# A change to a kernel

A Trainium2 kernel in raw Bass. Each change is traced through the code before it is run; then its result is given, and at the end why.

## The inputs

From the reference program:

~~~python
kernel_name = 'mk_xattn_ffn_d1_seqx_r8_7ddd89'
~~~

The reference program's inputs, by name, type and shape:

~~~text
x: float32 [64, 64, 256]
ctx_1024: float32 [64, 64, 128]
L0_xattn_Wq: float32 [256, 256]
L0_xattn_bq: float32 [256]
L0_xattn_Wk: float32 [128, 256]
L0_xattn_bk: float32 [256]
L0_xattn_Wv: float32 [128, 256]
L0_xattn_bv: float32 [256]
L0_xattn_Wkv_dca: float32 [128, 512]
L0_xattn_bkv_dca: float32 [512]
L0_xattn_qn_w: float32 [16]
L0_xattn_qn_b: float32 [16]
L0_xattn_kn_w: float32 [16]
L0_xattn_kn_b: float32 [16]
L0_xattn_kn_dca_w: float32 [16]
L0_xattn_kn_dca_b: float32 [16]
L0_xattn_Wo: float32 [256, 256]
L0_xattn_bo: float32 [256]
L0_ffn_router_weight: float32 [16, 256]
L0_ffn_e_bias: float32 [16]
L0_ffn_w_up: float32 [16, 256, 128]
L0_ffn_w_down: float32 [16, 128, 256]
L0_ffn_shared_up: float32 [256, 512]
L0_ffn_shared_down: float32 [512, 256]
~~~

## The kernel

This version passes the check below. Parts that the changes do not touch are left out, as marked.

~~~python
from contextlib import ExitStack
import concourse.bass as bass
from concourse import mybir
F32 = mybir.dt.float32
I32 = mybir.dt.int32
ALU = mybir.AluOpType
ACT = mybir.ActivationFunctionType
AX = mybir.AxisListType
P = 128
NB, SQ, D = 64, 64, 256
SK, KD = 64, 128
DCA = 16
SM = SK - DCA
# ... lines 14 to 18 left out
E, MI, SI = 16, 128, 512
NG, GSZ = 4, 4
PAIRS = NB // 2
GROUPS = PAIRS // 2
SETS = H // 4
# ... lines 24 to 40 stand in the diff
        self.eng, self.sem, self.per, self.n = eng, sem, per_step, 0
        self.base = step * per_step
    def done(self, ins):
        self.n += 1
        ins.then_inc(self.sem, 1)
        return self.n
    def need(self, k):
        self.eng.wait_ge(self.sem, self.base + k)
    def need_alone(self, k):
        self.wait_alone(self.eng, self.sem, self.base + k)
    def link(self, ins):
        self.need(self.done(ins))
    def end(self):
        assert self.n == self.per, (self.n, self.per)
def xattn_moe(nc, x, ctx, Wq, bq, Wk, bk, Wv, bv, Wkvd, bkvd, qn_w, qn_b, kn_w, kn_b, kd_w, kd_b, Wo, bo,
              router, e_bias, w_up, w_down, sh_up, sh_down, out):
    stack = ExitStack()
    with stack:
        def sb(name, shape, dt=F32):
            return stack.enter_context(nc.sbuf_tensor(name, shape, dt))
        def sem(name):
            return stack.enter_context(nc.semaphore(name))
        bank = [stack.enter_context(nc.psum_tensor(f"bank{i}", [P, 512], F32)) for i in range(4, 8)]
        score_ps = stack.enter_context(nc.psum_tensor("score_ps", [P, 2 * 512], F32))
        probsT_ps = stack.enter_context(nc.psum_tensor("probsT_ps", [P, 2, 512], F32))
        bank = [score_ps[:, 0:512], score_ps[:, 512:1024], probsT_ps[:, 0, :], probsT_ps[:, 1, :]] + \
# ... lines 67 to 74 stand in the diff
        zeros = sb("zeros", [P, D])
        half = sb("half", [P, 2])
# ... lines 77 to 88 left out
        ebias_sb = sb("ebias_sb", [P, E])
# ... lines 90 to 97 left out
        X2 = sb("X2", [P, PAIRS, D])
        XN2 = sb("XN2", [P, PAIRS, D])
# ... lines 100 to 105 stand in the diff
        x_in = sbl("x_in", [P, 2, D])
        y_in = sbl("y_in", [P, 2, KD])
# ... lines 108 to 138 left out
        kv_d = XN2[:, 0:4 * DT, :].rearrange("p (n c) d -> p n (c d)", c=2)
        sq_d = XN2[:, 4 * DT:6 * DT, :]
        kn_d = XN2[:, 6 * DT:8 * DT, :].rearrange("p (t c) d -> p t (c d)", c=2)
        loop_stack.close()
        up_sb = sb("up_sb", [P, E, KC, MI])
# ... lines 144 to 180 stand in the diff
        s_w = sem("projection_weights_loaded")
        s_wo = sem("output_weights_loaded")
        s_w1 = sem("shared_weights_loaded")
        s_w2 = sem("ffn_weights_loaded")
        s_zero = sem("slots_zeroed")
# ... lines 186 to 235 left out
        s_l = sem("logits_stored")
        s_stx = sem("xn2_stored")
        s_stT = sem("xn2T_stored")
# ... lines 239 to 248 left out
        s_iota = sem("tile_numbers_ready")
        s_xTc = [sem(f"xT_chunk_loaded{j}") for j in range(2)]
        s_u_ps = sem("shared_up_in_psum")
        s_r = sem("shared_relu_ready")
        s_hid = sem("shared_hidden_ready")
        s_d_ps = sem("shared_down_in_psum")
        s_x3 = sem("shared_added")
        s_ex = sem("router_exp_ready")
        s_oh = sem("experts_chosen")
        s_cnt_ps = sem("ranks_in_psum")
        s_cnt = sem("ranks_copied")
# ... lines 260 to 266 stand in the diff
        s_h_ps = sem("expert_up_in_psum")
# ... lines 268 to 273 left out
        s_ys = [sem(f"expert_out_stored{h}") for h in range(2)]
        s_gidx = sem("gather_indices_ready")
        s_g = [sem(f"rows_gathered{h}") for h in range(2)]
        s_gc = sem("combine_chain")
        s_res = sem("result_ready")
        s_out = [sem(f"result_stored{h}") for h in range(2)]
        x_rows = x.rearrange("b s d -> (b s) d")
        out_rows = out.rearrange("b s d -> (b s) d")
# ... lines 282 to 301 left out
        def wait_alone(eng, sem_, value):
            eng.wait_ge(sem_, value)
            eng.sem_inc(s_alone, 1)
        Chain.wait_alone = staticmethod(wait_alone)
# ... lines 306 to 309 left out
        def since(g, n):
            return not isinstance(g, int) or g >= n
# ... lines 312 to 318 left out
        def expert_loop(eng, step):
            step(0)
            with eng.Fori(1, STEPS - 1) as i:
                step(i)
            step(STEPS - 1)
# ... lines 324 to 330 left out
        def _(sp):
# ... lines 332 to 364 left out
            sp.dma_start(bo_sb[:, :], all_rows(bo)).then_inc(s_wo, 16)
            for k in range(KC):
                sp.dma_start(wo_sb[:, k, :], Wo[k * P:(k + 1) * P, :]).then_inc(s_wo, 16)
            sp.dma_start(ebias_sb[:, :], all_rows(e_bias)).then_inc(s_wo, 16)
            def store_dca():
                sp.wait_ge(d_kv, 2 * DT)
                values = kv_d[:, :, D:].rearrange("p (t b) n -> p b t n", b=2)
# ... lines 372 to 375 left out
            def replicate_v(g):
# ... lines 377 to 379 left out
                for c in range(2):
                    for u in range(2):
                        sp.dma_start(v_rep[64 * c:64 * c + SM, u, :].rearrange("p (b n) -> p b n", b=2),
                                     kv_sb[u * SM:(u + 1) * SM, :, D:]).then_inc(s_v, 16)
                        sp.dma_start(v_rep[64 * c + SM:64 * c + SK, u, :],
                                     vd_dram[bass.ds(2 * DCA * g + DCA * u, DCA), :]).then_inc(s_v, 16)
            def store_xn2(g):
                sp.wait_ge(s_xn2, g + 1)
                sp.dma_start(XN2[:, bass.ds(2 * g, 2), :], xn2[:, :, :]).then_inc(s_stx, 16)
            def store_xn2T(g):
                sp.wait_ge(s_x2T, g + 1)
                for k in range(KC):
                    sp.dma_start(xn2T_dram[k, :, bass.ds(256 * g, 256)],
# ... lines 393 to 400 stand in the diff
                if active(i + 3):
# ... lines 402 to 408 left out
                if isinstance(i, int) and i == GROUPS:
                    sp.wait_ge(s_stT, 32 * (GROUPS - 2))
                    load_chunks(0)
            def load_chunks(i):
                for j in range(2):
                    sp.dma_start(xT_ch[:, j, :, :],
                                 xn2T_dram[:, :, bass.ds(SCH * 2 * i + SCH * j, SCH)].rearrange("k p n -> p k n"))\
                        .then_inc(s_xTc[j], 16)
            store_dca()
            load_y(1)
            load_x(1)
# ... lines 420 to 458 stand in the diff
            pool.memset(zeros[:, :], 0.0).then_inc(s_const, 1)
# ... lines 460 to 464 left out
            pool.affine_select(out=ident[:, :], in_=ident[:, :], compare_op=ALU.not_equal, fill=1.0, base=0,
                               pattern=[[-1, P]], channel_multiplier=1).then_inc(s_const, 1)
            pool.affine_select(out=tri[:, :], in_=zeros[:, 0:P], compare_op=ALU.is_gt, fill=-1.0, base=0,
                               pattern=[[1, P]], channel_multiplier=-1).then_inc(s_const, 1)
            pool.affine_select(out=half[:, :], in_=ones[:, 0:2], compare_op=ALU.is_ge, fill=0.0, base=0,
                               pattern=[[-64, 2]], channel_multiplier=1).then_inc(s_const, 1)
            pool.affine_select(out=quad[:, :], in_=ones[:, 0:4], compare_op=ALU.is_ge, fill=0.0, base=0,
                               pattern=[[-32, 4]], channel_multiplier=1).then_inc(s_const, 1)
            pool.wait_ge(s_const, 10)
            pool.affine_select(out=half[:, :], in_=half[:, :], compare_op=ALU.is_ge, fill=0.0, base=63,
# ... lines 475 to 480 stand in the diff
                                   bo_sb[:, :].unsqueeze(1).to_broadcast([P, 2, D]), ALU.add).then_inc(s_xbo, 1)
            def normalise_q(g):
                pool.wait_ge(s_rstd, g + 1)
                if since(g, 1):
                    pool.wait_ge(s_qT_ps, 2 * g)
                for u in range(2):
                    pool.tensor_tensor(qn[:, u, :].rearrange("p (h s d) -> p h s d", h=H, s=2),
                                       q_sb[:, u, :].rearrange("p (h d) -> p h d", h=H).unsqueeze(2)
                                       .to_broadcast([P, H, 2, HD]),
                                       q_rstd2[:, u, :, :].unsqueeze(3).to_broadcast([P, H, 2, HD]),
                                       ALU.mult).then_inc(s_qn, 1)
# ... lines 492 to 507 left out
            pool.wait_ge(s_wo, 16 * 4)
            pool.wait_ge(d_kv, 2 * DT)
            pool.wait_ge(s_const, N_CONST)
            def step(i):
# ... lines 512 to 517 left out
                if active(i):
                    normalise_probs(i, 0)
# ... lines 520 to 556 stand in the diff
                return act.activation(dst, src, ACT.Copy)
            def copy_yT(g):
                act.wait_ge(s_yT_ps, g + 1)
                if since(g, 1):
# ... lines 561 to 567 left out
            def normalise_x(g):
# ... lines 569 to 571 left out
                for u in range(2):
                    last = act.activation(xn[:, u, :], x_in[:, u, :], ACT.Identity, bias=shift[:, u:u + 1],
                                          scale=rst[:, 1, 64 + u:65 + u])
                last.then_inc(s_xn, 1)
            def normalise_x2(g):
                act.wait_ge(s_shift, g + 5)
                if since(g, 1):
                    act.wait_ge(s_x2T_ps, g)
                    act.wait_ge(s_stx, 16 * g)
                for u in range(2):
                    row = X2[:, bass.ds(2 * g + u, 1), :].rearrange("p a n -> p (a n)")
                    last = act.activation(xn2[:, u, :], row, ACT.Identity, bias=shift[:, 2 + u:3 + u],
                                          scale=rst[:, 1, 66 + u:67 + u])
# ... lines 585 to 613 left out
            def exponent(g, u):
                act.wait_ge(s_sub, 2 * g + (u + 1))
                act.activation(probs[:, u, :, :], probs[:, u, :, :], ACT.Exp, scale=SCALE).then_inc(s_exp, 1)
# ... lines 617 to 625 left out
            def copy_xn2T(g):
                act.wait_ge(s_x2T_ps, g + 1)
                if since(g, 1):
                    act.wait_ge(s_l_ps, g)
                    act.wait_ge(s_stT, 32 * g)
                evac(xn2T[:, :, :, :].rearrange("p k u n -> p u k n"),
                     bank[7].rearrange("p (u k n) -> p u k n", u=2, k=KC)).then_inc(s_x2T, 1)
            def copy_logits(g):
# ... lines 634 to 639 stand in the diff
                if active(i):
# ... lines 641 to 664 left out
                    copy_logits(i - 2)
# ... lines 666 to 671 stand in the diff
            for n in range(2):
# ... lines 673 to 683 left out
            for t in range(DT):
                act.wait_ge(d_kT_ps, t + 1)
                act.activation(kdT[:, 8 * t:8 * t + 8, :, :],
                               dca_bank[t].rearrange("p (s u k) -> p u s k", s=SETS, u=8), ACT.Identity,
                               bias=ln_col[:, 5:6], scale=ln_col[:, 4:5]).then_inc(d_kT, 1)
            squares(0)
            act.dma_start(su_sb[:, :, :], sh_up.rearrange("(k p) n -> p k n", p=P)).then_inc(s_w1, 16)
# ... lines 691 to 702 stand in the diff
                        n = j * NM + m
                        act.wait_ge(s_u_ps, 2 * NM * i + (n + 1))
                        act.activation(relu[:, n % 2, :], bank[m], ACT.Relu).then_inc(s_r, 1)
                        if m == 0 and not is_first(i):
# ... lines 707 to 714 stand in the diff
                act.wait_ge(s_eT_ps, n + 1)
                if since(i, 1):
# ... lines 717 to 730 left out
            def expert_step(i):
                hidden(i, 0)
                hidden(i, 1)
                for h in range(2):
                    copy_actT(i, h)
                    if more_experts(i):
                        copy_tilesT(i + 1, h)
# ... lines 738 to 743 stand in the diff
            pe.wait_ge(d_in, 16 * 16)
# ... lines 745 to 919 left out
            pe.wait_ge(s_wo, 16 * 4)
            main_loop(pe, step)
            pe.wait_ge(s_w1, 32)
            pe.wait_ge(s_l, GROUPS)
            def shared_up(i, j):
                pe.wait_ge(s_xTc[j], 16 * i + 16)
                for m in range(NM):
                    if j or not is_first(i):
                        pe.wait_ge(s_r, 2 * NM * i + (j * NM + m + 1 - NM))
                    for k in range(KC):
                        last = pe.matmul(bank[m], su_sb[:, k, m * P:(m + 1) * P], xT_ch[:, j, k, :],
                                         start=(k == 0), stop=(k == KC - 1))
                    last.then_inc(s_u_ps, 1)
            def shared_down(i, j):
                pe.wait_ge(s_hid, 2 * NM * i + NM * (j + 1))
                if not is_first(i):
                    pe.wait_ge(s_x3, 2 * i - 1 + j)
                for t in range(SCH // P):
                    o = bank[4 + 2 * j + t // 2][:, (t % 2) * D:(t % 2 + 1) * D]
                    for m in range(NM):
# ... lines 940 to 968 stand in the diff
                n = 2 * i + h
                pe.wait_ge(s_xt[h], 16 * i + 16)
                if h or since(i, 1):
                    pe.wait_ge(s_eT, n)
                for j in range(UNROLL):
                    for k in range(KC):
                        last = pe.transpose(bank[2 + j // 2][:, ((j % 2) * KC + k) * P:((j % 2) * KC + k + 1) * P],
                                            xt[:, h, j, k * P:(k + 1) * P], ident[:, :])
# ... lines 977 to 1007 left out
            def expert_step(i):
                offs = [up(i, h) for h in range(2)]
                for h in range(2):
                    actT(i, h)
                    if more_experts(i):
                        tilesT(i + 1, h)
                    down(i, h, offs[h])
            tilesT(0, 0)
# ... lines 1016 to 1023 stand in the diff
                return w.rearrange("p (h d) -> p h d", h=H)
            ch = Chain(dve, s_ch, 31, 0)
            def centre(first, heads):
                means = wmean[:, first:first + len(heads), :]
                for i, w in enumerate(heads):
                    k = ch.done(dve.tensor_reduce(means[:, i, :], w, AX.X, ALU.add))
# ... lines 1030 to 1042 left out
            def ln_var(sem_, g, rows, bn_, mv_, col):
                ch = Chain(dve, sem_, N_LN, g)
# ... lines 1045 to 1202 left out
            for t in range(DT):
                dve.tensor_tensor(kn_d[:, t, :].rearrange("p (h b d) -> p b h d", h=H, b=2),
                                  kv_d[:, 2 * t:2 * t + 2, 0:D].rearrange("p b (h d) -> p b h d", h=H),
                                  rst_d[:, 1, 2 * t * H:2 * (t + 1) * H].rearrange("p (b h) -> p b h", b=2).unsqueeze(3)
                                  .to_broadcast([P, 2, H, HD]), ALU.mult).then_inc(d_kn, 1)
# ... lines 1208 to 1212 left out
            dve.tensor_scalar(q_bias2[:, :], slotm[:, :], ln_col[:, 1:2], None, ALU.mult)
            dve.tensor_scalar(k_w4[:, :], quad[:, :], ln_col[:, 2:3], None, ALU.mult)
            dve.tensor_scalar(k_b4[:, :], quad[:, :], ln_col[:, 3:4], None, ALU.mult).then_inc(s_prep, 1)
            ch.end()
            copy_qkv(0)
# ... lines 1218 to 1260 stand in the diff
                    rows = X2[:, bass.ds(8 * i + (4 * j + 2 * n), 2), :]
# ... lines 1262 to 1318 stand in the diff
                dve.wait_ge(s_er, 2 * i + (h + 1))
                if since(i, 1):
                    dve.wait_ge(s_aT_ps, 2 * i + (h - 1))
                dve.scalar_tensor_tensor(ea[:, h, :], bank[h], 0.0, er[:, h, :], ALU.max, ALU.mult).then_inc(s_ea, 1)
            def expert_out(i, h):
                dve.wait_ge(s_y_ps, 2 * i + (h + 1))
                if since(i, 1):
                    dve.wait_ge(s_ys[h], 16 * i)
                for c in range(2):
                    last = dve.tensor_copy(ey[:, h, 2 * c:2 * c + 2, :],
                                           bank[4 + 2 * h + c].rearrange("p (j d) -> p j d", j=2))
                last.then_inc(s_y, 1)
            def expert_step(i):
                expert_act(i, 0)
# ... lines 1333 to 1361 stand in the diff
        'L0_ffn_e_bias', 'L0_ffn_w_up', 'L0_ffn_w_down', 'L0_ffn_shared_up', 'L0_ffn_shared_down']
# ... lines 1363 to 1377 left out
~~~

## The check

Each version is built for the chip and then run in the instruction-level simulator with its race detector on. The run must end, and the outputs must be finite and agree with the reference within bounds. A version can fail by a data race, a semaphore race, a deadlock, NaN or inf, wrong values, a read of memory that it has not written, or a refusal by the build. The simulator fills memory that was never written with NaN and refuses most reads of bytes that still belong to an earlier tile.

## Change 1, to the kernel above

~~~diff
--- before.py
+++ after.py
@@ -24,17 +24,21 @@
 MR = 2 * SM
 CW = 4 * SK
 HP = H // 2
-SLOT_TILES = 80
+TT = PAIRS // 2
+SLOT_TILES = 48
 N_CONST = 12
 DT = PAIRS // 8
 UNROLL = 4
+GT = 2
 SLOTS = SLOT_TILES * P
 KC = D // P
 SCH = 512
 NCH = NB * SQ // SCH
 NM = SI // P
-STEPS = SLOT_TILES // (2 * UNROLL)
-LAST_SH = NCH // 2 - 1
+HSTEPS = SLOT_TILES // (2 * UNROLL)
+STEPS = 2 * HSTEPS
+GSTEPS = TT // (2 * GT)
+SH_FIRST = NCH // 4
 BIG = 1e30
 class Chain:
     def __init__(self, eng, sem, per_step, step):
@@ -67,8 +71,8 @@
                [b[:, :] for b in bank]
         vd_dram = nc.dram_tensor("vd_dram", [PAIRS * DCA, 2 * D], F32, kind="Internal").ap()
         xn2T_dram = nc.dram_tensor("xn2T_dram", [KC, P, NB * SQ], F32, kind="Internal").ap()
-        slot_x = nc.dram_tensor("slot_x", [SLOTS, D], F32, kind="Internal").ap()
-        slot_y = nc.dram_tensor("slot_y", [SLOTS, D], F32, kind="Internal").ap()
+        slot_x = [nc.dram_tensor(f"slot_x{f}", [SLOTS, D], F32, kind="Internal").ap() for f in range(2)]
+        slot_y = [nc.dram_tensor(f"slot_y{f}", [SLOTS, D], F32, kind="Internal").ap() for f in range(2)]
         ident = sb("ident", [P, P])
         tri = sb("tri", [P, P])
         ones = sb("ones", [P, P])
@@ -100,6 +104,28 @@
         logits = sb("logits", [P, PAIRS, E])
         xT_ch = sb("xT_ch", [P, 2, KC, SCH])
         kdT = sb("kdT", [P, PAIRS, SETS, DCA])
+        sig = sb("sig", [P, PAIRS, E])
+        sel = sb("sel", [P, PAIRS, E])
+        pair_sums = sb("pair_sums", [P, TT * NG, 6])
+        gsum = sb("gsum", [P, TT, NG])
+        gtmp = sb("gtmp", [P, TT, NG])
+        goh = sb("goh", [P, 2, TT, NG])
+        oh = sb("oh", [P, 2, PAIRS, E])
+        etmp = sb("etmp", [P, PAIRS, E])
+        tile_cnt = sb("tile_cnt", [P, PAIRS, E])
+        top = sb("top", [P, TT])
+        gate = sb("gate", [P, 3, PAIRS])
+        slot = sb("slot", [P, 2, PAIRS])
+        slot_i = sb("slot_i", [P, 2, PAIRS], I32)
+        count = sb("count", [P, 6, E])
+        count_i = sb("count_i", [P, 2, E], I32)
+        tile_no = sb("tile_no", [1, SLOT_TILES, 1])
+        past = sb("past", [1, SLOT_TILES, E])
+        eoff = sb("eoff", [1, SLOT_TILES // UNROLL, UNROLL])
+        digit = sb("digit", [1, 1, UNROLL])
+        packed = sb("packed", [1, 2 * HSTEPS])
+        packed_i = sb("packed_i", [1, 2 * STEPS], I32)
+        desc = sb("desc", [P, 1, E])
         loop_stack = ExitStack()
         def sbl(name, shape, dt=F32):
             return loop_stack.enter_context(nc.sbuf_tensor(name, shape, dt))
@@ -144,37 +170,15 @@
         down_sb = sb("down_sb", [P, E, D])
         relu = sb("relu", [P, 2, SCH])
         hid = sb("hid", [P, 2, SI // P, SCH])
-        sig = sb("sig", [P, PAIRS, E])
-        sel = sb("sel", [P, PAIRS, E])
-        pair_sums = sb("pair_sums", [P, PAIRS * NG, 6])
-        gsum = sb("gsum", [P, PAIRS, NG])
-        gtmp = sb("gtmp", [P, PAIRS, NG])
-        goh = sb("goh", [P, 2, PAIRS, NG])
-        oh = sb("oh", [P, 2, PAIRS, E])
-        etmp = sb("etmp", [P, PAIRS, E])
-        tile_cnt = sb("tile_cnt", [P, PAIRS, E])
-        top = sb("top", [P, PAIRS])
-        gate = sb("gate", [P, 3, PAIRS])
-        slot = sb("slot", [P, 2, PAIRS])
-        slot_i = sb("slot_i", [P, 2, PAIRS], I32)
-        count = sb("count", [P, 6, E])
-        count_i = sb("count_i", [P, 2, E], I32)
-        tile_no = sb("tile_no", [1, SLOT_TILES, 1])
-        past = sb("past", [1, SLOT_TILES, E])
-        eoff = sb("eoff", [1, SLOT_TILES // UNROLL, UNROLL])
-        digit = sb("digit", [1, 1, UNROLL])
-        packed = sb("packed", [1, SLOT_TILES // UNROLL])
-        packed_i = sb("packed_i", [1, SLOT_TILES // UNROLL], I32)
-        desc = sb("desc", [P, 1, E])
         er = sb("er", [P, 2, UNROLL * MI])
         ea = sb("ea", [P, 2, UNROLL * MI])
         eaT = sb("eaT", [P, 2, UNROLL * P])
-        gidx = sb("gidx", [P, 2, 2, UNROLL], I32)
+        gidx = sb("gidx", [P, 2, 2, GT], I32)
         xt = XN2[:, 0:2 * UNROLL, :].rearrange("p (h j) d -> p h j d", h=2)
         xtT = XN2[:, 2 * UNROLL:4 * UNROLL, :].rearrange("p (h j) (k n) -> p h j k n", h=2, k=KC)
-        ey = XN2[:, 4 * UNROLL:6 * UNROLL, :].rearrange("p (h j) d -> p h j d", h=2)
-        gath = XN2[:, 0:4 * UNROLL, :].rearrange("p (h k j) d -> p h k j d", h=2, k=2)
-        res = XN2[:, 4 * UNROLL:6 * UNROLL, :].rearrange("p (h j) d -> p h j d", h=2)
+        ey = sb("ey", [P, 2, UNROLL, D])
+        gath = kdT[:, :, :, :].rearrange("p (h k j t) s d -> p h k j (t s d)", h=2, k=2, j=GT)
+        res = sb("res", [P, 2, GT, D])
         s_alone = sem("waits_alone")
         s_wd = sem("dca_weights_loaded")
         s_wl = sem("head_vectors_loaded")
@@ -260,7 +264,7 @@
         s_slot = sem("slots_ready")
         s_eoff = sem("tile_experts_ready")
         s_rt = sem("routing_chain")
-        s_scat = sem("rows_scattered")
+        s_scat = [sem(f"rows_scattered{f}") for f in range(2)]
         s_xt = [sem(f"slot_tiles_loaded{h}") for h in range(2)]
         s_eT_ps = sem("slot_tilesT_in_psum")
         s_eT = sem("slot_tilesT_ready")
@@ -393,8 +397,9 @@
                                  xn2T[:, k, :, :].rearrange("p u n -> p (u n)")).then_inc(s_stT, 16)
             def zero_slots(g):
                 rows = SLOTS // GROUPS
-                sp.dma_start(slot_x[bass.ds(rows * g, rows), :].rearrange("(t p) d -> p t d", p=P),
-                             zeros[:, :].unsqueeze(1).to_broadcast([P, rows // P, D])).then_inc(s_zero, 16)
+                for f in range(2):
+                    sp.dma_start(slot_x[f][bass.ds(rows * g, rows), :].rearrange("(t p) d -> p t d", p=P),
+                                 zeros[:, :].unsqueeze(1).to_broadcast([P, rows // P, D])).then_inc(s_zero, 16)
             def step(i):
                 if active(i + 1):
                     replicate_v(i + 1)
@@ -420,39 +425,57 @@
             main_loop(sp, step)
             sp.wait_ge(s_stT, 32 * GROUPS)
             sp.wait_ge(s_stx, 16 * GROUPS)
-            with sp.Fori(1, NCH // 2) as i:
+            for i in range(1, SH_FIRST + 1):
                 sp.wait_ge(s_u_ps, 2 * NM * i)
                 load_chunks(i)
-            sp.wait_ge(s_scat, 16 * 2 * PAIRS)
-            def tiles(dram, i, h):
-                return dram[bass.ds(UNROLL * P * (2 * i + h), UNROLL * P), :].rearrange("(j p) d -> p j d", p=P)
-            def load_tiles(i, h):
+            def tiles(dram, n):
+                return dram[bass.ds(UNROLL * P * n, UNROLL * P), :].rearrange("(j p) d -> p j d", p=P)
+            def load_tiles(f, i, h):
                 if since(i, 1):
                     wait_alone(sp, s_eT_ps, 2 * i + (h - 1))
-                sp.dma_start(xt[:, h, :, :], tiles(slot_x, i, h)).then_inc(s_xt[h], 16)
-            def store_tiles(i, h):
+                sp.dma_start(xt[:, h, :, :], tiles(slot_x[f], 2 * i + (h - 2 * HSTEPS * f))).then_inc(s_xt[h], 16)
+            def store_tiles(f, i, h):
                 wait_alone(sp, s_y, 2 * i + (h + 1))
-                sp.dma_start(tiles(slot_y, i, h), ey[:, h, :, :]).then_inc(s_ys[h], 16)
-            def expert_step(i, more):
+                sp.dma_start(tiles(slot_y[f], 2 * i + (h - 2 * HSTEPS * f)), ey[:, h, :, :]).then_inc(s_ys[h], 16)
+            def store_out(n):
                 for h in range(2):
-                    if more:
-                        load_tiles(i + 2, h)
-                    store_tiles(i, h)
+                    sp.wait_ge(s_res, 2 * n + (h + 1))
+                    sp.dma_start(out_rows[bass.ds(2 * GT * P * n + GT * P * h, GT * P), :]
+                                 .rearrange("(j p) d -> p j d", p=P), res[:, h, :, :]).then_inc(s_out[h], 16)
+            sp.wait_ge(s_scat[0], 16 * 2 * TT)
             for i in range(2):
                 for h in range(2):
-                    load_tiles(i, h)
-            with sp.Fori(0, STEPS - 2) as i:
-                expert_step(i, True)
-            expert_step(STEPS - 2, False)
-            expert_step(STEPS - 1, False)
-            with sp.Fori(0, PAIRS // (2 * UNROLL)) as i:
+                    load_tiles(0, i, h)
+            with sp.Fori(0, HSTEPS - 2) as i:
                 for h in range(2):
-                    sp.wait_ge(s_res, 2 * i + (h + 1))
-                    sp.dma_start(out_rows[bass.ds(UNROLL * P * (2 * i + h), UNROLL * P), :]
-                                 .rearrange("(j p) d -> p j d", p=P), res[:, h, :, :]).then_inc(s_out[h], 16)
+                    load_tiles(0, i + 2, h)
+                    store_tiles(0, i, h)
+            sp.wait_ge(s_scat[1], 16 * 2 * TT)
+            for i in range(HSTEPS - 2, HSTEPS):
+                for h in range(2):
+                    load_tiles(1, i + 2, h)
+                    store_tiles(0, i, h)
+            with sp.Fori(HSTEPS, STEPS - GSTEPS) as i:
+                for h in range(2):
+                    load_tiles(1, i + 2, h)
+                    store_tiles(1, i, h)
+            with sp.Fori(STEPS - GSTEPS, STEPS - 2) as i:
+                for h in range(2):
+                    load_tiles(1, i + 2, h)
+                    store_tiles(1, i, h)
+                store_out(i - (STEPS - GSTEPS))
+            for i in range(STEPS - 2, STEPS):
+                for h in range(2):
+                    store_tiles(1, i, h)
+                store_out(i - (STEPS - GSTEPS))
+            for i in range(SH_FIRST + 1, NCH // 2):
+                sp.wait_ge(s_u_ps, 2 * NM * i)
+                load_chunks(i)
+            with sp.Fori(GSTEPS, 2 * GSTEPS) as n:
+                store_out(n)
             for h in range(2):
-                sp.wait_ge(s_out[h], 16 * (PAIRS // (2 * UNROLL)))
-            sp.wait_ge(s_alone, 4 * GROUPS + PAIRS // UNROLL + 4 * STEPS - 2)
+                sp.wait_ge(s_out[h], 16 * 2 * GSTEPS)
+            sp.wait_ge(s_alone, 4 * GROUPS + 4 * GSTEPS + 4 * STEPS - 2)
         @block.gpsimd
         def _(pool):
             pool.memset(ones[:, :], 1.0).then_inc(s_const, 1)
@@ -475,6 +498,12 @@
                                pattern=[[64, 2]], channel_multiplier=-1).then_inc(s_const, 1)
             pool.affine_select(out=quad[:, :], in_=quad[:, :], compare_op=ALU.is_ge, fill=0.0, base=31,
                                pattern=[[32, 4]], channel_multiplier=-1).then_inc(s_const, 1)
+            pool.iota(tile_no[:, :, :], pattern=[[1, SLOT_TILES]], base=0, channel_multiplier=0,
+                      allow_small_or_imprecise_dtypes=True).then_inc(s_iota, 1)
+            for j in range(UNROLL):
+                pool.memset(digit[:, :, j:j + 1], float(E ** j)).then_inc(s_iota, 1)
+            pool.iota(desc[:, :, :], pattern=[[-1, E]], base=E, channel_multiplier=0,
+                      allow_small_or_imprecise_dtypes=True).then_inc(s_iota, 1)
             def add_bo(g):
                 pool.wait_ge(s_x, 16 * g + 16)
                 pool.tensor_tensor(X2[:, bass.ds(2 * g, 2), :], x_in[:, :, :],
@@ -520,37 +549,36 @@
                     normalise_probs(i, 1)
             add_bo(0)
             main_loop(pool, step)
-            pool.wait_ge(s_l, GROUPS)
-            pool.iota(tile_no[:, :, :], pattern=[[1, SLOT_TILES]], base=0, channel_multiplier=0,
-                      allow_small_or_imprecise_dtypes=True).then_inc(s_iota, 1)
-            for j in range(UNROLL):
-                pool.memset(digit[:, :, j:j + 1], float(E ** j)).then_inc(s_iota, 1)
-            pool.iota(desc[:, :, :], pattern=[[-1, E]], base=E, channel_multiplier=0,
-                      allow_small_or_imprecise_dtypes=True).then_inc(s_iota, 1)
-            pool.wait_ge(s_slot, 1)
-            pool.wait_ge(s_zero, 16 * GROUPS)
+            pool.wait_ge(s_zero, 32 * GROUPS)
             pool.wait_ge(s_stx, 16 * GROUPS)
-            for t in range(PAIRS):
-                for k in range(2):
-                    pool.indirect_dma_start(slot_x[:, :], bass.IndirectOffsetOnAxis(ap=slot_i[:, k, t:t + 1], axis=0),
-                                            XN2[:, t, :], None).then_inc(s_scat, 16)
+            for f in range(2):
+                pool.wait_ge(s_slot, f + 1)
+                for t in range(TT * f, TT * f + TT):
+                    for k in range(2):
+                        pool.indirect_dma_start(slot_x[f][:, :],
+                                                bass.IndirectOffsetOnAxis(ap=slot_i[:, k, t:t + 1], axis=0),
+                                                XN2[:, t, :], None).then_inc(s_scat[f], 16)
+            def gather(f, n):
+                for h in range(2):
+                    if since(n, 1):
+                        pool.wait_ge(s_res, 2 * n + (h - 1))
+                    pool.tensor_copy(gidx[:, h, :, :], slot_i[:, :, bass.ds(2 * GT * n + GT * h, GT)])\
+                        .then_inc(s_gidx, 1)
+                    wait_alone(pool, s_gidx, 2 * n + (h + 1))
+                    for j in range(GT):
+                        for k in range(2):
+                            pool.indirect_dma_start(gath[:, h, k, j, :], None, slot_y[f][:, :],
+                                                    bass.IndirectOffsetOnAxis(ap=gidx[:, h, k, j:j + 1], axis=0))\
+                                .then_inc(s_g[h], 16)
+            for h in range(2):
+                pool.wait_ge(s_ys[h], 16 * HSTEPS)
+            gather(0, 0)
+            with pool.Fori(1, GSTEPS) as n:
+                gather(0, n)
             for h in range(2):
                 pool.wait_ge(s_ys[h], 16 * STEPS)
-            def gather(i):
-                for h in range(2):
-                    if since(i, 1):
-                        pool.wait_ge(s_res, 2 * i + (h - 1))
-                    pool.tensor_copy(gidx[:, h, :, :], slot_i[:, :, bass.ds(UNROLL * (2 * i + h), UNROLL)])\
-                        .then_inc(s_gidx, 1)
-                    wait_alone(pool, s_gidx, 2 * i + (h + 1))
-                    for j in range(UNROLL):
-                        for k in range(2):
-                            pool.indirect_dma_start(gath[:, h, k, j, :], None, slot_y[:, :],
-                                                    bass.IndirectOffsetOnAxis(ap=gidx[:, h, k, j:j + 1], axis=0))\
-                                .then_inc(s_g[h], 16)
-            gather(0)
-            with pool.Fori(1, PAIRS // (2 * UNROLL)) as i:
-                gather(i)
+            with pool.Fori(GSTEPS, 2 * GSTEPS) as n:
+                gather(1, n)
         @block.scalar
         def _(act):
             def evac(dst, src):
@@ -634,6 +662,10 @@
                 act.wait_ge(s_l_ps, g + 1)
                 evac(logits[:, bass.ds(2 * g, 2), :], bank[4][:, 0:2 * E].rearrange("p (u e) -> p u e", u=2))\
                     .then_inc(s_l, 1)
+            def router_exp(f):
+                act.wait_ge(s_l, GROUPS // 2 * (f + 1))
+                act.activation(sig[:, TT * f:TT * f + TT, :], logits[:, TT * f:TT * f + TT, :], ACT.Exp, scale=-1.0)\
+                    .then_inc(s_ex, 1)
             def step(i):
                 if active(i - 1):
                     copy_ctx(i - 1, 1)
@@ -666,6 +698,8 @@
                 if active(i):
                     copy_ctx(i, 0)
                     copy_probsT(i, 1)
+                if isinstance(i, int) and i == GROUPS:
+                    router_exp(0)
             for n in range(2):
                 act.wait_ge(d_yT_ps, n + 1)
                 evac(yT_d[:, DT * n:DT * n + DT, :], bank[n].rearrange("p (n k) -> p n k", n=DT)).then_inc(d_yT, 1)
@@ -691,12 +725,11 @@
             act.dma_start(sd_sb[:, :, :], sh_down.rearrange("(k p) n -> p k n", p=P)).then_inc(s_w1, 16)
             act.wait_ge(s_prep, 1)
             main_loop(act, step)
+            router_exp(1)
             act.wait_ge(s_stT, 32 * GROUPS)
             act.wait_ge(s_stx, 16 * GROUPS)
-            act.wait_ge(s_l, GROUPS)
             act.dma_start(up_sb[:, :, :, :], w_up.rearrange("e (k p) i -> p e k i", p=P)).then_inc(s_w2, 16)
             act.dma_start(down_sb[:, :, :], w_down.rearrange("e i d -> i e d")).then_inc(s_w2, 16)
-            act.activation(sig[:, :, :], logits[:, :, :], ACT.Exp, scale=-1.0).then_inc(s_ex, 1)
             def shared_step(i):
                 for j in range(2):
                     for m in range(NM):
@@ -707,8 +740,7 @@
                             act.wait_ge(s_d_ps, 2 * i - 1 + j)
                         act.wait_ge(s_r, 2 * NM * i + (n + 1))
                         act.activation(hid[:, j, m, :], relu[:, n % 2, :], ACT.Square).then_inc(s_hid, 1)
-            shared_step(0)
-            with act.Fori(1, NCH // 2) as i:
+            for i in range(SH_FIRST):
                 shared_step(i)
             def copy_tilesT(i, h):
                 n = 2 * i + h
@@ -738,6 +770,8 @@
             copy_tilesT(0, 0)
             copy_tilesT(0, 1)
             expert_loop(act, expert_step)
+            with act.Fori(SH_FIRST, NCH // 2) as i:
+                shared_step(i)
         @block.tensor
         def _(pe):
             pe.wait_ge(s_const, N_CONST)
@@ -940,29 +974,30 @@
                         last = pe.matmul(o, hid[:, j, m, t * P:(t + 1) * P], sd_sb[:, m, :],
                                          start=(m == 0), stop=(m == NM - 1))
                 last.then_inc(s_d_ps, 1)
-            def ranks():
-                pe.wait_ge(s_oh, 1)
-                chosen = etmp[:, :, :].rearrange("p t e -> p (t e)")
-                pe.wait_ge(s_r, 2 * NM)
-                pe.matmul(bank[0], tri[:, :], chosen, start=True, stop=True)
-                pe.matmul(bank[1], ones[:, :], chosen, start=True, stop=True).then_inc(s_cnt_ps, 1)
+            def ranks(f):
+                pe.wait_ge(s_oh, f + 1)
+                chosen = etmp[:, TT * f:TT * f + TT, :].rearrange("p t e -> p (t e)")
+                for n, counts in enumerate((tri, ones)):
+                    last = pe.matmul(bank[n][:, 0:TT * E], counts[:, :], chosen, start=True, stop=True)
+                last.then_inc(s_cnt_ps, 1)
             shared_up(0, 0)
             shared_up(0, 1)
+            pe.wait_ge(s_r, 2 * NM)
+            ranks(0)
             shared_down(0, 0)
-            ranks()
             shared_down(0, 1)
             pe.wait_ge(s_cnt, 1)
-            with pe.Fori(1, LAST_SH) as i:
-                shared_up(i, 0)
-                shared_up(i, 1)
-                shared_down(i, 0)
-                shared_down(i, 1)
-            shared_up(LAST_SH, 0)
-            shared_up(LAST_SH, 1)
-            pe.wait_ge(s_eoff, 1)
+            shared_up(1, 0)
+            pe.wait_ge(s_r, 3 * NM)
+            ranks(1)
+            pe.wait_ge(s_cnt, 2)
+            shared_up(1, 1)
+            shared_down(1, 0)
+            shared_down(1, 1)
+            pe.wait_ge(s_eoff, 2)
             pe.wait_ge(s_w2, 32)
-            pe.wait_ge(s_r, NM * NCH)
-            pe.wait_ge(s_x3, 2 * LAST_SH)
+            pe.wait_ge(s_r, 2 * NM * SH_FIRST)
+            pe.wait_ge(s_x3, 2 * SH_FIRST)
             up_w = up_sb[:, :, :, :].rearrange("p e k i -> p (e k i)")
             down_w = down_sb[:, :, :].rearrange("p e d -> p (e d)")
             def tilesT(i, h):
@@ -1016,8 +1051,11 @@
             tilesT(0, 1)
             expert_loop(pe, expert_step)
             pe.wait_ge(s_y, 2 * STEPS)
-            shared_down(LAST_SH, 0)
-            shared_down(LAST_SH, 1)
+            with pe.Fori(SH_FIRST, NCH // 2) as i:
+                shared_up(i, 0)
+                shared_up(i, 1)
+                shared_down(i, 0)
+                shared_down(i, 1)
         @block.vector
         def _(dve):
             def heads_of(w):
@@ -1218,43 +1256,92 @@
             x_stats(1)
             head_vars(0)
             main_loop(dve, step)
-            dve.wait_ge(s_stT, 32 * GROUPS)
-            dve.wait_ge(s_stx, 16 * GROUPS)
-            dve.wait_ge(s_ex, 1)
-            dve.wait_ge(s_wo, 16 * 4)
-            dve.wait_ge(s_iota, 2 + UNROLL)
-            ch = Chain(dve, s_rt, 74, 0)
-            link = ch.link
             def by_tile(v, n):
-                return v.unsqueeze(2).to_broadcast([P, PAIRS, n])
-            link(dve.tensor_scalar(sig[:, :, :], sig[:, :, :], 1.0, None, ALU.add))
-            link(dve.reciprocal(sig[:, :, :], sig[:, :, :]))
-            link(dve.tensor_tensor(sel[:, :, :], sig[:, :, :],
-                                   ebias_sb[:, :].unsqueeze(1).to_broadcast([P, PAIRS, E]), ALU.add))
-            s4 = sel[:, :, :].rearrange("p t (g e) -> p (t g) e", e=GSZ)
-            ch.done(dve.tensor_tensor(pair_sums[:, :, 0:2], s4[:, :, 0:2], s4[:, :, 2:4], ALU.add))
-            ch.done(dve.tensor_tensor(pair_sums[:, :, 2:3], s4[:, :, 0:1], s4[:, :, 3:4], ALU.add))
-            ch.done(dve.tensor_tensor(pair_sums[:, :, 3:4], s4[:, :, 1:2], s4[:, :, 2:3], ALU.add))
-            link(dve.tensor_tensor(pair_sums[:, :, 4:6], s4[:, :, 0:4:2], s4[:, :, 1:4:2], ALU.add))
-            gs = gsum[:, :, :]
-            link(dve.tensor_reduce(gs.rearrange("p t g -> p (t g)"), pair_sums[:, :, :], AX.X, ALU.max))
-            def argmax(values, tmp, onehot, n):
-                first = desc[:, :, E - n:E].to_broadcast([P, PAIRS, n])
+                return v.unsqueeze(2).to_broadcast([P, TT, n])
+            def argmax(link, values, tmp, onehot, n):
+                first = desc[:, :, E - n:E].to_broadcast([P, TT, n])
                 link(dve.tensor_reduce(top[:, :], values, AX.X, ALU.max))
                 link(dve.tensor_tensor(tmp, values, by_tile(top[:, :], n), ALU.is_equal))
                 link(dve.tensor_tensor(tmp, tmp, first, ALU.mult))
                 link(dve.tensor_reduce(top[:, :], tmp, AX.X, ALU.max))
                 link(dve.tensor_tensor(onehot, tmp, by_tile(top[:, :], n), ALU.is_equal))
-            argmax(gs, gtmp[:, :, :], goh[:, 0, :, :], NG)
-            link(dve.scalar_tensor_tensor(gs, goh[:, 0, :, :], -BIG, gs, ALU.mult, ALU.add))
-            argmax(gs, gtmp[:, :, :], goh[:, 1, :, :], NG)
-            link(dve.tensor_tensor(gtmp[:, :, :], goh[:, 0, :, :], goh[:, 1, :, :], ALU.add))
-            link(dve.tensor_tensor(s4, s4, gtmp[:, :, :].rearrange("p t g -> p (t g)").unsqueeze(2)
-                                   .to_broadcast([P, PAIRS * NG, GSZ]), ALU.mult))
-            argmax(sel[:, :, :], etmp[:, :, :], oh[:, 0, :, :], E)
-            link(dve.scalar_tensor_tensor(sel[:, :, :], oh[:, 0, :, :], -BIG, sel[:, :, :], ALU.mult, ALU.add))
-            argmax(sel[:, :, :], etmp[:, :, :], oh[:, 1, :, :], E)
-            dve.tensor_tensor(etmp[:, :, :], oh[:, 0, :, :], oh[:, 1, :, :], ALU.add).then_inc(s_oh, 1)
+            def routing(f):
+                ch = Chain(dve, s_rt, 72, f)
+                link = ch.link
+                half_tiles = slice(TT * f, TT * f + TT)
+                score, choice, tmp, cnt = (b[:, half_tiles, :] for b in (sig, sel, etmp, tile_cnt))
+                first, second = oh[:, 0, half_tiles, :], oh[:, 1, half_tiles, :]
+                dve.wait_ge(s_ex, f + 1)
+                link(dve.tensor_scalar(score, score, 1.0, None, ALU.add))
+                link(dve.reciprocal(score, score))
+                link(dve.tensor_tensor(choice, score, ebias_sb[:, :].unsqueeze(1).to_broadcast([P, TT, E]), ALU.add))
+                s4 = choice.rearrange("p t (g e) -> p (t g) e", e=GSZ)
+                ch.done(dve.tensor_tensor(pair_sums[:, :, 0:2], s4[:, :, 0:2], s4[:, :, 2:4], ALU.add))
+                ch.done(dve.tensor_tensor(pair_sums[:, :, 2:3], s4[:, :, 0:1], s4[:, :, 3:4], ALU.add))
+                ch.done(dve.tensor_tensor(pair_sums[:, :, 3:4], s4[:, :, 1:2], s4[:, :, 2:3], ALU.add))
+                link(dve.tensor_tensor(pair_sums[:, :, 4:6], s4[:, :, 0:4:2], s4[:, :, 1:4:2], ALU.add))
+                gs = gsum[:, :, :]
+                link(dve.tensor_reduce(gs.rearrange("p t g -> p (t g)"), pair_sums[:, :, :], AX.X, ALU.max))
+                argmax(link, gs, gtmp[:, :, :], goh[:, 0, :, :], NG)
+                link(dve.scalar_tensor_tensor(gs, goh[:, 0, :, :], -BIG, gs, ALU.mult, ALU.add))
+                argmax(link, gs, gtmp[:, :, :], goh[:, 1, :, :], NG)
+                link(dve.tensor_tensor(gtmp[:, :, :], goh[:, 0, :, :], goh[:, 1, :, :], ALU.add))
+                link(dve.tensor_tensor(s4, s4, gtmp[:, :, :].rearrange("p t g -> p (t g)").unsqueeze(2)
+                                       .to_broadcast([P, TT * NG, GSZ]), ALU.mult))
+                argmax(link, choice, tmp, first, E)
+                link(dve.scalar_tensor_tensor(choice, first, -BIG, choice, ALU.mult, ALU.add))
+                argmax(link, choice, tmp, second, E)
+                dve.tensor_tensor(tmp, first, second, ALU.add).then_inc(s_oh, 1)
+                dve.wait_ge(s_cnt_ps, f + 1)
+                ch.done(dve.tensor_copy(choice.rearrange("p t e -> p (t e)"), bank[0][:, 0:TT * E]))
+                dve.tensor_copy(cnt.rearrange("p t e -> p (t e)"), bank[1][:, 0:TT * E]).then_inc(s_cnt, 1)
+                third = pair_sums[:, :, :].rearrange("p a b -> p (a b)")[:, 0:TT * E].rearrange("p (t e) -> p t e", e=E)
+                src, dsts, step, cur = cnt, [tmp, third], 1, 0
+                dve.wait_ge(s_cnt, f + 1)
+                while step < TT:
+                    dst = dsts[cur % 2]
+                    ch.done(dve.tensor_copy(dst[:, 0:step, :], src[:, 0:step, :]))
+                    link(dve.tensor_tensor(dst[:, step:, :], src[:, step:, :], src[:, 0:TT - step, :], ALU.add))
+                    src, step, cur = dst, 2 * step, cur + 1
+                link(dve.tensor_tensor(choice, choice, src, ALU.add))
+                link(dve.tensor_scalar(count_i[:, 0, :], src[:, TT - 1, :], float(P - 1), None, ALU.add))
+                link(dve.tensor_scalar(count_i[:, 1, :], count_i[:, 0, :], 7, None, ALU.logical_shift_right))
+                link(dve.tensor_copy(count[:, 0, :], count_i[:, 1, :]))
+                step, cur = 1, 0
+                while step < E:
+                    ch.done(dve.tensor_copy(count[:, cur + 1, 0:step], count[:, cur, 0:step]))
+                    link(dve.tensor_tensor(count[:, cur + 1, step:], count[:, cur, step:], count[:, cur, 0:E - step],
+                                           ALU.add))
+                    step, cur = 2 * step, cur + 1
+                ends = count[:, cur, :]
+                link(dve.tensor_tensor(count[:, 5, :], ends, count[:, 0, :], ALU.subtract))
+                link(dve.tensor_scalar(count[:, 5, :], count[:, 5, :], float(P), None, ALU.mult))
+                link(dve.tensor_tensor(choice, choice, count[:, 5, :].unsqueeze(1).to_broadcast([P, TT, E]), ALU.add))
+                for k, onehot in enumerate((first, second)):
+                    link(dve.tensor_tensor(tmp, choice, onehot, ALU.mult))
+                    link(dve.tensor_reduce(slot[:, k, half_tiles], tmp, AX.X, ALU.add))
+                dve.tensor_copy(slot_i[:, :, half_tiles], slot[:, :, half_tiles]).then_inc(s_slot, 1)
+                link(dve.tensor_tensor(past[:, :, :], tile_no[:, :, :].to_broadcast([1, SLOT_TILES, E]),
+                                       ends[0:1, :].unsqueeze(1).to_broadcast([1, SLOT_TILES, E]), ALU.is_ge))
+                link(dve.tensor_reduce(eoff[:, :, :].rearrange("a s j -> a (s j)"), past[:, :, :], AX.X, ALU.add))
+                link(dve.scalar_tensor_tensor(eoff[:, :, :], eoff[:, :, :], float(E - 1), digit[:, :, :]
+                                              .to_broadcast([1, SLOT_TILES // UNROLL, UNROLL]), ALU.min, ALU.mult))
+                link(dve.tensor_reduce(packed[:, :], eoff[:, :, :], AX.X, ALU.add))
+                dve.tensor_copy(packed_i[:, 2 * HSTEPS * f:2 * HSTEPS * (f + 1)], packed[:, :]).then_inc(s_eoff, 1)
+                for k, onehot in enumerate((first, second)):
+                    link(dve.tensor_tensor(choice, score, onehot, ALU.mult))
+                    link(dve.tensor_reduce(gate[:, k, half_tiles], choice, AX.X, ALU.add))
+                total = gate[:, 2, half_tiles]
+                link(dve.tensor_tensor(total, gate[:, 0, half_tiles], gate[:, 1, half_tiles], ALU.add))
+                link(dve.tensor_scalar(total, total, 1e-20, None, ALU.add))
+                link(dve.reciprocal(total, total))
+                link(dve.tensor_tensor(gate[:, 0:2, half_tiles], gate[:, 0:2, half_tiles],
+                                       total.unsqueeze(1).to_broadcast([P, 2, TT]), ALU.mult))
+                ch.end()
+            dve.wait_ge(s_wo, 16 * 4)
+            dve.wait_ge(s_iota, 2 + UNROLL)
+            routing(0)
+            routing(1)
             def shared_add(i, j):
                 dve.wait_ge(s_d_ps, 2 * i + (j + 1))
                 for n in range(2):
@@ -1262,57 +1349,7 @@
                     last = dve.tensor_tensor(rows, bank[4 + 2 * j + n].rearrange("p (t d) -> p t d", t=2), rows,
                                              ALU.add)
                 last.then_inc(s_x3, 1)
-            dve.wait_ge(s_cnt_ps, 1)
-            ch.done(dve.tensor_copy(sel[:, :, :].rearrange("p t e -> p (t e)"), bank[0]))
-            dve.tensor_copy(tile_cnt[:, :, :].rearrange("p t e -> p (t e)"), bank[1]).then_inc(s_cnt, 1)
-            step, cur = 1, 0
-            dve.wait_ge(s_cnt, 1)
-            third = pair_sums[:, :, :].rearrange("p a b -> p (a b)")[:, 0:PAIRS * E].rearrange("p (t e) -> p t e", e=E)
-            src = tile_cnt[:, :, :]
-            dsts = [etmp[:, :, :], third]
-            while step < PAIRS:
-                dst = dsts[cur % 2]
-                ch.done(dve.tensor_copy(dst[:, 0:step, :], src[:, 0:step, :]))
-                link(dve.tensor_tensor(dst[:, step:, :], src[:, step:, :], src[:, 0:PAIRS - step, :], ALU.add))
-                src, step, cur = dst, 2 * step, cur + 1
-            link(dve.tensor_tensor(sel[:, :, :], sel[:, :, :], src, ALU.add))
-            link(dve.tensor_scalar(count_i[:, 0, :], src[:, PAIRS - 1, :], float(P - 1), None, ALU.add))
-            link(dve.tensor_scalar(count_i[:, 1, :], count_i[:, 0, :], 7, None, ALU.logical_shift_right))
-            link(dve.tensor_copy(count[:, 0, :], count_i[:, 1, :]))
-            step, cur = 1, 0
-            while step < E:
-                ch.done(dve.tensor_copy(count[:, cur + 1, 0:step], count[:, cur, 0:step]))
-                link(dve.tensor_tensor(count[:, cur + 1, step:], count[:, cur, step:], count[:, cur, 0:E - step],
-                                       ALU.add))
-                step, cur = 2 * step, cur + 1
-            ends = count[:, cur, :]
-            link(dve.tensor_tensor(count[:, 5, :], ends, count[:, 0, :], ALU.subtract))
-            link(dve.tensor_scalar(count[:, 5, :], count[:, 5, :], float(P), None, ALU.mult))
-            link(dve.tensor_tensor(sel[:, :, :], sel[:, :, :],
-                                   count[:, 5, :].unsqueeze(1).to_broadcast([P, PAIRS, E]), ALU.add))
-            for k in range(2):
-                link(dve.tensor_tensor(etmp[:, :, :], sel[:, :, :], oh[:, k, :, :], ALU.mult))
-                link(dve.tensor_reduce(slot[:, k, :], etmp[:, :, :], AX.X, ALU.add))
-            dve.tensor_copy(slot_i[:, :, :], slot[:, :, :]).then_inc(s_slot, 1)
-            link(dve.tensor_tensor(past[:, :, :], tile_no[:, :, :].to_broadcast([1, SLOT_TILES, E]),
-                                   ends[0:1, :].unsqueeze(1).to_broadcast([1, SLOT_TILES, E]), ALU.is_ge))
-            link(dve.tensor_reduce(eoff[:, :, :].rearrange("a s j -> a (s j)"), past[:, :, :], AX.X, ALU.add))
-            link(dve.scalar_tensor_tensor(eoff[:, :, :], eoff[:, :, :], float(E - 1), digit[:, :, :]
-                                          .to_broadcast([1, SLOT_TILES // UNROLL, UNROLL]), ALU.min, ALU.mult))
-            link(dve.tensor_reduce(packed[:, :], eoff[:, :, :], AX.X, ALU.add))
-            dve.tensor_copy(packed_i[:, :], packed[:, :]).then_inc(s_eoff, 1)
-            for k in range(2):
-                link(dve.tensor_tensor(sel[:, :, :], sig[:, :, :], oh[:, k, :, :], ALU.mult))
-                link(dve.tensor_reduce(gate[:, k, :], sel[:, :, :], AX.X, ALU.add))
-            link(dve.tensor_tensor(gate[:, 2, :], gate[:, 0, :], gate[:, 1, :], ALU.add))
-            link(dve.tensor_scalar(gate[:, 2, :], gate[:, 2, :], 1e-20, None, ALU.add))
-            link(dve.reciprocal(gate[:, 2, :], gate[:, 2, :]))
-            link(dve.tensor_tensor(gate[:, 0:2, :], gate[:, 0:2, :],
-                                   gate[:, 2, :].unsqueeze(1).to_broadcast([P, 2, PAIRS]), ALU.mult))
-            ch.end()
-            shared_add(0, 0)
-            shared_add(0, 1)
-            with dve.Fori(1, LAST_SH) as i:
+            for i in range(SH_FIRST):
                 for j in range(2):
                     shared_add(i, j)
             def expert_act(i, h):
@@ -1333,29 +1370,36 @@
                 expert_act(i, 1)
                 expert_out(i, 0)
                 expert_out(i, 1)
-            expert_loop(dve, expert_step)
-            shared_add(LAST_SH, 0)
-            shared_add(LAST_SH, 1)
-            def combine(i):
+            def combine(n):
                 for h in range(2):
-                    dve.wait_ge(s_g[h], 16 * 2 * UNROLL * (i + 1))
-                    if since(i, 1):
-                        dve.wait_ge(s_out[h], 16 * i)
-                    for j in range(UNROLL):
-                        t = 2 * UNROLL * i + (UNROLL * h + j)
+                    dve.wait_ge(s_g[h], 16 * 2 * GT * (n + 1))
+                    if since(n, 1):
+                        dve.wait_ge(s_out[h], 16 * n)
+                    for j in range(GT):
+                        t = 2 * GT * n + (GT * h + j)
                         last = dve.scalar_tensor_tensor(res[:, h, j, :], gath[:, h, 0, j, :], gate[:, 0, bass.ds(t, 1)],
                                                         X2[:, bass.ds(t, 1), :].rearrange("p a d -> p (a d)"),
                                                         ALU.mult, ALU.add)
                     last.then_inc(s_gc, 1)
-                    dve.wait_ge(s_gc, 2 * i + (h + 1))
-                    for j in range(UNROLL):
-                        t = 2 * UNROLL * i + (UNROLL * h + j)
+                    dve.wait_ge(s_gc, 2 * n + (h + 1))
+                    for j in range(GT):
+                        t = 2 * GT * n + (GT * h + j)
                         last = dve.scalar_tensor_tensor(res[:, h, j, :], gath[:, h, 1, j, :], gate[:, 1, bass.ds(t, 1)],
                                                         res[:, h, j, :], ALU.mult, ALU.add)
                     last.then_inc(s_res, 1)
+            expert_step(0)
+            with dve.Fori(1, STEPS - GSTEPS) as i:
+                expert_step(i)
+            expert_step(STEPS - GSTEPS)
             combine(0)
-            with dve.Fori(1, PAIRS // (2 * UNROLL)) as i:
-                combine(i)
+            with dve.Fori(STEPS - GSTEPS + 1, STEPS) as i:
+                expert_step(i)
+                combine(i - (STEPS - GSTEPS))
+            with dve.Fori(SH_FIRST, NCH // 2) as i:
+                for j in range(2):
+                    shared_add(i, j)
+                    dve.wait_ge(s_x3, 2 * i + (j + 1))
+                    combine(2 * i + j)
 _INS = ['x', 'ctx_1024', 'L0_xattn_Wq', 'L0_xattn_bq', 'L0_xattn_Wk', 'L0_xattn_bk', 'L0_xattn_Wv', 'L0_xattn_bv',
         'L0_xattn_Wkv_dca', 'L0_xattn_bkv_dca', 'L0_xattn_qn_w', 'L0_xattn_qn_b', 'L0_xattn_kn_w', 'L0_xattn_kn_b',
         'L0_xattn_kn_dca_w', 'L0_xattn_kn_dca_b', 'L0_xattn_Wo', 'L0_xattn_bo', 'L0_ffn_router_weight',
~~~

### Trace

1. Hunks in order.
- Constants: TT=16, SLOT_TILES=48, GT=2, HSTEPS=6, STEPS=12, GSTEPS=4, SH_FIRST=2. NCH=8, so there are four shared steps, 0 to 3.
- `slot_x`, `slot_y` become two DRAM tensors each.
- Routing buffers move ahead of the loop stack; `pair_sums`, `gsum`, `gtmp`, `goh`, `top` halve; `ey`, `res` become own buffers; `gath` moves onto `kdT`.
- `s_scat` becomes a pair of semaphores; `zero_slots` issues two DMAs.
- SP: new load, store and output order. Pool: iotas early, two scatters, two gather phases.
- ACT: `router_exp(f)`; shared steps 0-1 before the experts, 2-3 after.
- PE: `ranks(f)` twice on banks 0 and 1; shared steps 2-3 after the experts.
- DVE: `routing(f)` twice; `combine` interleaved with experts and shared adds.

2. Capacity. A half has 16·128·2 = 4096 assignments, 32 full tiles. Padding for 16 experts adds at most 15 tiles, giving 47, under 48. `rows = SLOTS // GROUPS` = 384, three tiles, so 16 calls cover all 6144 rows of each tensor. Each call adds 32, matching `s_zero, 32 * GROUPS`.

3. Shape of `gath`. The printed `kdT` write splits a 512-wide bank as s, u=8, k=16 (DCA), so SETS=4. `kdT` holds 32·4·16 = 2048 floats. The view has h=k=j=2, t=4, and (t s d) = 4·4·16 = 256 = D, contiguous. Is `kdT` still live? The gather waits on `s_ys[h] >= 16 * HSTEPS`, behind stores, DVE, and PE expert work that follows PE's main loop. The old readers are finished.

4. XN2 aliasing. `xt` is tiles 0-7, `xtT` tiles 8-15. Scatter 0 reads tiles 0-15 and scatter 1 reads 16-31. SP waits `s_scat[0], 16 * 2 * TT` = 512 before any load into `xt`; ACT writes `xtT` only after those loads. Could `ey` overwrite rows that scatter 1 still reads? `ey` is now separate, so this closes.

5. Routing chain length. The old constant was 74 with five scan doublings over 32 tiles; 16 tiles need four, each counted twice, so 72 is right. Base is 72·f. The scan ends in `third`: destinations are tmp, third, tmp, third. `third` uses 256 of 384 floats. The later multiply into `tmp` does not touch it.

6. Routing dependences. Half 1 reuses `count`, `past`, `packed`, `gsum`; all are DVE's own, their producers are linked before reads, and half 0's readers are covered by `s_rt` links before half 1 writes. Is `etmp` overwritten while PE reads it? The scan starts after `dve.wait_ge(s_cnt_ps, f + 1)`, so the matmuls have ended. `slot_i` half 1 is disjoint from half 0, which scatter 0 reads. `packed_i` receives 12 entries at 0 and 12 at 12, filling 24. PE waits `s_eoff, 2`.

7. Early initialisation. DVE waits `s_iota, 2 + UNROLL` = 6; Pool posts one, four and one. The targets are outside the loop stack now, so dropping `pool.wait_ge(s_l, GROUPS)` exposes no loop buffer. DVE's dropped `s_stT`/`s_stx` waits covered routing writes that used to alias loop storage. Its later `ea` and `ey` writes are behind `s_w2`, whose DMAs ACT issues after both waits.

8. `router_exp(0)` at ACT step 16 needs `s_l` 8. `copy_logits(i - 2)` has reached well past group 7. Groups 0-7 are logits tiles 0-15, the exact read; `router_exp(1)` needs 16, after the loop.

9. PSUM for ranks. `ranks(0)` follows `s_r >= 8`, all relus of shared step 0. DVE copies banks 0 and 1; PE waits `s_cnt, 1` before `shared_up(1, 0)`. `ranks(1)` follows `s_r >= 12`, when all four relus of (1,0) have read; `s_cnt, 2` precedes `shared_up(1, 1)`. The Trainium skill's PSUM page makes two engines on one bank and quadrant an error. Here PE is held off banks 0-1 during each DVE copy, and its intervening `shared_down` uses banks 4-7.

10. Does ranks inside the shared steps form a cycle? `ranks(1)` needs `s_oh` 2, which needs routing(0) finished (`s_cnt_ps` 1, posted) and `s_ex` 2 (before ACT's shared steps). ACT step 1 needs `s_d_ps` 1 then 2, both issued before `shared_up(1,0)`. `shared_down(1,0)` needs `s_x3` 1, after routing(1), whose `s_cnt_ps` 2 was posted earlier. No cycle.

11. SP expert trips. First loop i=0..3 loads 2..5 from half 0 and stores 0..3. Then i=4,5 load 6,7 with index 2·6+(0-12)=0. Next i=6,7 load 8,9. Then i=8,9 load 10,11 and output n=0,1. Finally i=10,11 store and output n=2,3. The last tile group is 22+1-12=11, rows to 6144 exactly.

12. Interleaved output. `store_out(0)` needs combine(0), which DVE runs after `expert_step(8)`. That step's tiles were loaded at trip 6. Combine(0) needs the half-0 gather, which needs stores 0-5. SP has passed these. Trip 9 needs combine(1), after expert 9, and gather(0,1) needs only combine(0). Trips 10 and 11 repeat this, with tiles 10-11 already loaded. It closes.

13. Semaphores shared by several DMAs. The DMA page warns that a later DMA's partial increments can satisfy an earlier count. For Pool's `s_ys` 96: store 6 follows `expert_out(6,h)`, which waits `s_ys[h], 16 * 6`. So store 5 has landed before store 6 can issue. For `s_g[h]`, the next batch waits on `s_res`; for `s_xt[h]`, load i waits for the transpose of i-1; for `s_out[h]`, combine(n) waits 16n. The halves of `s_scat` are separate. No early pass appears.

14. Gather and combine. There are eight combines, n=0..7, four tiles each. Pool's n=4,h=0 wait is `s_res` 7, exactly combine(3,0). Four DMAs per half give 64 per n, matching `16 * 2 * GT * (n + 1)`. `gidx` is waited for through `s_gidx` before use.

15. Shared tail. `shared_add(2,j)` covers X2 tiles 16+4j to 19+4j, the tiles of `combine(4+j)`. DVE waits `s_x3, 2 * i + (j + 1)` between them. For combines 0-3, PE waited `s_x3` 4 before the experts, so those sums have completed. SP's `load_chunks(3)` needs `s_u_ps` 24, from PE's `shared_up(2)` using chunks loaded earlier. PE needs `s_y` 24, posted before DVE's combine(3). `store_out(4)` comes after the chunk load, so `shared_up(3)` is not blocked by it.

16. End count of `s_alone`: loads 22, stores 24, together 4·12-2; gathers 2·8 = 16 = 4·GSTEPS. It matches.

17. Space. The moved routing buffers add about 20 KiB beside the loop buffers; after the loop, `ey` and `res` add 12 KiB while routing storage shrinks. The remaining allocations are left out, so the total cannot be formed. The expert register load and `more_experts` are left out as well.

18. Forecast: no fault is found in the printed lines. The riskiest access is the half-0 gather while half-1 experts still store; separate `slot_y` tensors and the `expert_out` wait on `s_ys[h]` close it. Residual risk is SBUF space and the omitted lines.

Verdict before the run: it passes the check (chance of passing: 82 in 100).

### Result

The version passed the check.

## Why change 1 passed

A near version failed with a data race:

~~~text
RaceCondition: Single-core race (core 0)
READ(X2) without proper synchronization with prior op WRITE(X2) which is DVE instruction #1087, but this READ is only synchronized with DVE instructions through #1084.
Prior Instruction I-5127 : DVE TensorTensor out=[dt.float32@X2_set:R[DVE_tmp_5134][[8192, 128], [1, 512]]] in=[dt.float32@bank4_set:[[512, 128], [1, 512]], dt.float32@X2_set:R[DVE_tmp_5134][[8192, 128], [1, 512]]] op=AluOpType.add 
[cut]
~~~

From that version to this one:

~~~diff
--- before.py
+++ after.py
@@ -1399,4 +1399,5 @@
                 for j in range(2):
                     shared_add(i, j)
+                    dve.wait_ge(s_x3, 2 * i + (j + 1))
                     combine(2 * i + j)
 _INS = ['x', 'ctx_1024', 'L0_xattn_Wq', 'L0_xattn_bq', 'L0_xattn_Wk', 'L0_xattn_bk', 'L0_xattn_Wv', 'L0_xattn_bv',
~~~

The place most likely to break is the new tail loop on the vector engine, where `shared_add(i, j)` writes rows of `X2` and `combine(2 * i + j)` reads the same rows straight after. For i=2, j=0 both cover tiles 16 to 19.

Program order on that engine does not order the pair: the Trainium skill's VectorE page says the DRAIN does not make a same-engine read-after-write safe and that a semaphore does. `combine` waits for `s_g[h]` and `s_out[h]`, neither of which the add raises.

The line that keeps it right is `dve.wait_ge(s_x3, 2 * i + (j + 1))`, with `s_x3` raised by the last add of the call. The near version lacks exactly that line. Its message names a `READ(X2)` against a DVE `TensorTensor` add from `bank4_set` into `X2_set`, DVE instruction #1087, with the read synchronized only through #1084. That operand form fits `shared_add` with j=0; the reader is cut off, and is likely the first `scalar_tensor_tensor` of `combine`.

Combines 0 to 3 read sums whose completion PE already required with `pe.wait_ge(s_x3, 2 * SH_FIRST)` before expert work.

On a chip. No chip run of this version is shown, and a pass in the simulator leaves that open.

The trace in hindsight. Step 15 decided it: it names the wait between the add and the combine over the same four tiles. Step 18 ranks another access as riskiest, the half-0 gather during half-1 stores; that is a judgement, and separate `slot_y` tensors do close it.

Step 7 says "DVE's dropped `s_stT`/`s_stx` waits covered routing writes that used to alias loop storage. Its later `ea` and `ey` writes are behind `s_w2`": true for both. It does not name `res`, which is first written in `combine(0)`, also after expert work, so the omission leaves nothing open.

Steps 8 and 17 lean on left-out lines. The pass settles space and the build; the left-out `more_experts` gave no fault in this run.

To carry over. When a change puts a vector-engine read directly after a vector-engine write of the same SBUF rows, look for a semaphore wait on the write's completion between them.
